# A change to a kernel

A Trainium2 kernel in Tile. Each change is traced through the code before it is run; then its result is given, and at the end why.

## The inputs

From the reference program:

~~~python
kernel_name = 'mk_seq_preln_d2_jaxref_r4_c1d18b'
~~~

The reference program's inputs, by name, type and shape:

~~~text
L0_attn_x: float32 [4, 1024, 256]
L0_attn_w_attn: float32 [256, 768]
L0_attn_b_attn: float32 [768]
L0_attn_w_proj: float32 [256, 256]
L0_attn_b_proj: float32 [256]
L0_ffn_router_w: float32 [256, 4]
L0_ffn_router_b: float32 [4]
L0_ffn_wq: float32 [4, 256, 256]
L0_ffn_bq: float32 [4, 256]
L0_ffn_wk: float32 [4, 256, 256]
L0_ffn_bk: float32 [4, 256]
L0_ffn_wv: float32 [4, 256, 256]
L0_ffn_bv: float32 [4, 256]
L0_ffn_wo: float32 [4, 256, 256]
L0_ffn_bo: float32 [4, 256]
L1_attn_Wq: float32 [256, 256]
L1_attn_Wk: float32 [256, 256]
L1_attn_Wv: float32 [256, 256]
L1_attn_Wo: float32 [256, 256]
L1_ffn_gate_w: float32 [256, 64]
L1_ffn_shared_gate_w: float32 [256, 1]
L1_ffn_shared_gate_up_w: float32 [256, 1024]
L1_ffn_shared_down_w: float32 [512, 256]
L1_ffn_expert_gate_up_w: float32 [64, 256, 256]
L1_ffn_expert_down_w: float32 [64, 128, 256]
~~~

## The kernel

This version passes the check below. Parts that the changes do not touch are left out, as marked.

~~~python
from contextlib import ExitStack
import numpy as np
import concourse.bass as bass
import concourse.tile as tile
from concourse import mybir
from concourse.masks import make_identity
from concourse._compat import with_exitstack
F32 = mybir.dt.float32
BF16 = mybir.dt.bfloat16
U32 = mybir.dt.uint32
I32 = mybir.dt.int32
AF = mybir.ActivationFunctionType
ALU = mybir.AluOpType
AX = mybir.AxisListType
PSUM = bass.MemoryType.PSUM
DRAM = bass.MemoryType.DRAM
P = 128
B, T, C = 4, 1024, 256
H, HD = 16, 16
VW = HD + 1
NG = 4
NT = T // P
NTOK = B * T
E0 = 4
E1, TOPK, CAP = 64, 8, 128
I1, IS = 128, 512
# ... lines 27 to 31 left out
XW = C + E1 + 1
NROW = NTOK + CAP
NSLOT = E1 * CAP
IN_ORDER = {getattr(mybir.EngineType, e) for e in ("PE", "DVE", "Activation")}
class Kernel:
    def __init__(self, ctx, tc, ins, out):
        self.tc, self.nc, self.ins, self.out = tc, tc.nc, ins, out
        nc = self.nc
        self.const = ctx.enter_context(tc.tile_pool(name="const", bufs=1))
        self.xpool = ctx.enter_context(tc.tile_pool(name="x", bufs=1))
        self.npool = ctx.enter_context(tc.tile_pool(name="xnT", bufs=2))
        self.small = ctx.enter_context(tc.tile_pool(name="small", bufs=2))
        self.sent = []
        self.x = []
        self.xnT_of = {}
        for b in range(B):
# ... lines 48 to 50 left out
            self.x.append(t)
        self.ident = self.const.tile([P, P], F32, tag="ident", name="ident")
        make_identity(nc, self.ident)
        self.z = self.const.tile([P, NTOK // P], F32, tag="z", name="z")
    def norm(self, b, ps, rows=None, pool=None):
        nc = self.nc
        x = self.x[b]
        mv = self.small.tile([P, NT, 2], F32, tag="mv", name="mv")
        for i in range(NT):
            st = self.small.tile([P, 6], F32, tag="st", name="st")
            nc.vector.bn_stats(st, x[:, i, :])
            nc.vector.bn_aggr(mv[:, i, :], st)
            if i == 3:
# ... lines 64 to 69 stand in the diff
        shift = self.small.tile([P, NT], F32, tag="shift", name="shift")
        nc.vector.scalar_tensor_tensor(shift, mv[:, :, 0], -1.0, rstd, ALU.mult, ALU.mult)
        xnT = (pool or self.npool).tile([P, 2, T], F32, tag="xnT", name="xnT")
        for h in range(2):
            if rows is None:
                part, here = self.new_rows(4), range(4)
            elif h == 0:
                part, here = rows, range(NT)
            else:
                here = ()
            for i in here:
                k = 4 * h + i
                nc.gpsimd.tensor_scalar(
                    part[:, i, 0:C], x[:, k, :], rstd[:, k : k + 1], shift[:, k : k + 1],
                    ALU.mult, ALU.add,
# ... lines 85 to 89 left out
            pt = ps.tile([P, 2, 4, P], F32, tag="s", name="pt")
            for q in range(4):
                for c in range(2):
                    nc.tensor.transpose(
                        pt[:, c, q, :], part[:, (4 * h if rows is not None else 0) + q, c * P : (c + 1) * P],
                        self.ident,
                    )
            nc.scalar.copy(
                xnT[:, :, h * 512 : (h + 1) * 512], pt.rearrange("p c q t -> p c (q t)")
            )
        self.xnT_of[b] = xnT
    def open_attention(self, ctx):
        tc, nc = self.tc, self.nc
        self.ps = ctx.enter_context(tc.tile_pool(name="ps", bufs=2, space=PSUM))
        self.ps_m = ctx.enter_context(tc.tile_pool(name="ps_m", bufs=3, space=PSUM))
        self.ps_av = ctx.enter_context(tc.tile_pool(name="ps_av", bufs=1, space=PSUM))
        self.qk = ctx.enter_context(tc.tile_pool(name="qk", bufs=3))
        self.pp = ctx.enter_context(tc.tile_pool(name="pp", bufs=6))
        self.p2 = ctx.enter_context(tc.tile_pool(name="p2", bufs=2))
        held = ctx.enter_context(tc.tile_pool(name="held", bufs=1))
        self.v_buf, self.mx_buf = [], []
        for k in range(2):
            v = held.tile([P, NT, H * VW + 32 - VW], F32, tag=f"v{k}", name=f"v{k}")
            nc.gpsimd.memset(v, 1.0)
            self.v_buf.append(v)
            m = held.tile([P, 4, 4, 32], F32, tag=f"mx{k}", name=f"mx{k}")
            nc.vector.memset(m, 0.0)
            self.mx_buf.append(m)
        self.n_v = self.n_mx = 0
        self.ident_b = held.tile([P, P], BF16, tag="ident_b", name="ident_b")
        nc.vector.tensor_copy(self.ident_b, self.ident)
        self.mask_kq = held.tile([P, P], BF16, tag="mask_kq", name="mask_kq")
        nc.gpsimd.memset(self.mask_kq, 0.0)
        nc.gpsimd.affine_select(
            self.mask_kq, self.mask_kq, pattern=[[1, P]], compare_op=ALU.is_ge, fill=NEG, base=0,
            channel_multiplier=-1,
        )
        self.mask = held.tile([P, P], F32, tag="mask", name="mask")
        nc.gpsimd.memset(self.mask, 0.0)
        nc.gpsimd.affine_select(
            self.mask, self.mask, pattern=[[-1, P]], compare_op=ALU.is_ge, fill=NEG, base=0,
            channel_multiplier=1,
# ... lines 132 to 135 left out
    def project(self, w, g, xnT, name, n=NT):
        nc = self.nc
        pt = self.ps.tile([P, 2, 512], F32, tag="s", name=name)
        for h in range((n + 3) // 4):
            wd = min(512, n * P - h * 512)
            for c in range(2):
                nc.tensor.matmul(
                    pt[:, h, 0:wd],
                    lhsT=w[:, c, g * P : (g + 1) * P],
                    rhs=xnT[:, c, h * 512 : h * 512 + wd],
# ... lines 146 to 149 left out
    def project_v(self, w, xnT, v, n=NT):
        nc = self.nc
        for h in range((n + 3) // 4):
            m = min(4, n - 4 * h)
            pt = self.ps.tile([P, 4, C], F32, tag="s", name="pv")
            for q in range(m):
                i = 4 * h + q
                for c in range(2):
                    nc.tensor.matmul(
                        pt[:, q, :],
                        lhsT=xnT[:, c, i * P : (i + 1) * P],
# ... lines 161 to 169 left out
    def out_bias(self, pool, tag, bv, bo, wo):
        nc = self.nc
        col = self.p2.tile([P, 2], F32, tag="bcol", name="bcol")
        nc.sync.dma_start(out=col, in_=bv.rearrange("o (c p) -> p (o c)", p=P))
        rep = self.p2.tile([P, 2, P], F32, tag="brep", name="brep", bufs=1)
        nc.vector.tensor_copy(rep, col.unsqueeze(2).to_broadcast([P, 2, P]))
        row = self.p2.tile([P, C], F32, tag="brow", name="brow", bufs=1)
        nc.sync.dma_start(out=row, in_=bo.to_broadcast([P, C]))
# ... lines 178 to 188 left out
    def units_of(self, job, causal):
# ... lines 190 to 193 left out
        for g in range(NG):
            for k, (at, w) in enumerate(halves):
                nq = w // P
                u = dict(job=job, g=g, k=k, q0=at, nq=nq, es={}, last=k == len(halves) - 1)
                parts = halves[: k + 1] if causal else halves
# ... lines 199 to 208 left out
    def max_width(self, u, step, causal):
        q, half, _ = step
# ... lines 211 to 225 left out
    def both(self, a, b, causal):
        nc = self.nc
        masks, after = [], []
# ... lines 229 to 286 left out
    def set_max(self, u):
# ... lines 288 to 301 left out
        part = u["qk"][0][:, u["q0"] : u["q0"] + nq * P]
# ... lines 303 to 349 left out
    def project_out(self, y, wo, give, n=NT):
        nc = self.nc
        yield
        for h in range((n + 3) // 4):
# ... lines 354 to 363 left out
            po = self.ps.tile([P, 4, C], F32, tag="s", name="po")
# ... lines 365 to 372 left out
    def add_to_x(self, b):
        def give(i, m, po):
            xs = self.x[b][:, i : i + m, :]
            self.nc.vector.tensor_tensor(xs, po, xs, ALU.add)
# ... lines 377 to 380 left out
    def _run_attention(self, jobs, causal):
        units = [u for job in jobs for u in self.units_of(job, causal)]
        ahead, behind, starts = [], [], {}
# ... lines 384 to 393 left out
        def begin(name, u, parts, now=False):
# ... lines 395 to 407 left out
        def divide(u):
            parts = self.divide(u)
# ... lines 410 to 428 left out
        held = []
        ended, divides, slow = [], [], []
        before = 0
# ... lines 432 to 444 left out
        for tick in range(len(ahead) + lead + 4):
# ... lines 446 to 462 left out
            if u is not None and not u["left"]:
                begin("set_max", u, self.set_max(u), True)
            while late and late[0][0] <= tick:
                _, u, kt, half = late.pop(0)
                if (u["g"], u["k"], kt, half) == (0, 0, u["kts"][0], 0):
                    settle(u["job"]["valued"])
                self.times_v(u, kt, half)
                if kt == u["kts"][-1] and half == 1:
# ... lines 471 to 473 left out
                    divides.append(u["divide"])
                    if u["g"] == NG - 1 and u["last"]:
                        begin("finish", u, finish(u))
                        ended.append(u["finish"])
            if b is not None and len(b[0]["es"][b[1][0]]) == 2:
                late += [(tick + 2 + h, b[0], b[1][0], h) for h in range(2)]
            for _ in range((len(running) + 3) // 4):
                parts = running.pop(0)
                if next(parts, self) is not self:
                    running.append(parts)
            if slow and next(slow[0], self) is self:
                slow.pop(0)
# ... lines 486 to 488 left out
        for parts in slow:
            settle(parts)
# ... lines 491 to 498 left out
    def layer0_attn(self):
        tc, nc, ins = self.tc, self.nc, self.ins
        wp, rp = self.w1, self.r1
        wq = self.load_w(wp, "wq", ins["a_wq"], 512)
        wk = self.load_w(wp, "wk", ins["a_wk"], 512)
        wv = self.load_w(wp, "wv", ins["a_wv"], C)
        wo = self.load_w(wp, "wo", ins["a_wo"], C)
# ... lines 506 to 509 left out
        nc.vector.tensor_scalar(bq, bq, 0.25, None, ALU.mult)
        bias = self.out_bias(rp, "a_bias", ins["a_bv"], ins["a_bo"], wo)
        kc = self.p2.tile([P, T], F32, tag="kc", name="kc")
# ... lines 513 to 515 left out
        for b in range(B):
            def prepare(job, b=b):
                yield from self.norm(b, self.ps, self.new_rows())
                job["xnT"] = self.xnT_of[b]
                self.add_bias(b, bias)
            def values(job):
                job["v"] = self.next_v()
                yield from self.project_v(wv, job["xnT"], job["v"])
            def make_qk(job, g):
                qa = self.qk.tile([P, T], F32, tag="qa", name="qa")
                ka = self.qk.tile([P, T], F32, tag="ka", name="ka")
                job["qk", g] = qa, ka
                pq = self.project(wq, g, job["xnT"], "pq")
# ... lines 529 to 532 left out
                pk = self.project(wk, g, job["xnT"], "pk")
                nc.vector.scalar_tensor_tensor(
                    ka, pk, bk[:, g : g + 1], kc, ALU.add, ALU.add
                )
                yield
            def finish(job, b=b):
                yield from self.project_out(job["y"], wo, self.add_to_x(b))
            jobs.append(dict(n=NT, prepare=prepare, make_qk=make_qk, values=values, finish=finish))
            jobs[b]["then"] = self.route0(b)
        self.run_attention(jobs, causal=True)
    def open_ffn(self, ctx):
        tc = self.tc
        self.r1 = ctx.enter_context(tc.tile_pool(name="r1", bufs=1))
        self.got = ctx.enter_context(tc.tile_pool(name="got", bufs=3))
        self.w1 = ctx.enter_context(tc.tile_pool(name="w1", bufs=2))
        dram = ctx.enter_context(tc.tile_pool(name="d1", bufs=1, space=DRAM))
        self.xc = [dram.tile([E0 * T, C], F32, tag=f"xc{b}", name=f"xc{b}") for b in range(B)]
# ... lines 550 to 552 left out
    def ffn_constants(self):
        nc, ins, rp, fp = self.nc, self.ins, self.r1, self.f1
# ... lines 555 to 557 left out
        nc.sync.dma_start(out=self.rb, in_=ins["r_b"].to_broadcast([P, E0]))
        self.tie = rp.tile([P, E0, E0], F32, tag="tie", name="tie")
        nc.gpsimd.memset(self.tie, 1.0)
        nc.gpsimd.affine_select(
            self.tie, self.tie, pattern=[[1, E0], [-1, E0]], compare_op=ALU.is_gt, fill=0.0, base=0,
            channel_multiplier=0,
        )
        self.f_bq = rp.tile([P, E0, NG], F32, tag="bq", name="bq")
        self.f_bk = rp.tile([P, E0, NG], F32, tag="bk", name="bk")
        nc.sync.dma_start(out=self.f_bq, in_=ins["f_bq"])
# ... lines 568 to 585 stand in the diff
        )
        self.base = rp.tile([P, E0], F32, tag="base", name="base")
        nc.gpsimd.iota(
            self.base, pattern=[[T, E0]], base=0, channel_multiplier=0,
            allow_small_or_imprecise_dtypes=True,
        )
        self.tiles = rp.tile([1, NT], F32, tag="tiles", name="tiles")
        nc.gpsimd.iota(
            self.tiles, pattern=[[P, NT]], base=0, channel_multiplier=0,
# ... lines 595 to 598 left out
    def route0(self, b):
        nc, rp, sm = self.nc, self.r1, self.small
        rows = self.new_rows()
        yield from self.norm(b, self.ps, rows)
        xnT = self.xnT_of[b]
# ... lines 604 to 607 left out
        for i in range(NT):
            for c in range(2):
                nc.tensor.matmul(
                    lg[:, i, :], lhsT=xnT[:, c, i * P : (i + 1) * P], rhs=self.rw[:, c, :],
# ... lines 612 to 614 left out
        nc.vector.tensor_tensor(pr, lg, self.rb.unsqueeze(1).to_broadcast([P, NT, E0]), ALU.add)
        yield from self.softmax(pr, pr, E0)
        square = [P, NT, E0, E0]
        of, other = pr.unsqueeze(3).to_broadcast(square), pr.unsqueeze(2).to_broadcast(square)
        gt = sm.tile(square, F32, tag="gt", name="gt")
        nc.vector.tensor_tensor(gt, other, of, ALU.is_gt)
        eq = sm.tile(square, F32, tag="eq", name="eq")
        nc.vector.tensor_tensor(eq, other, of, ALU.is_equal)
        nc.vector.tensor_tensor(eq, eq, self.tie.unsqueeze(1).to_broadcast(square), ALU.mult)
        nc.vector.tensor_tensor(gt, gt, eq, ALU.add)
        rank = sm.tile([P, NT, E0], F32, tag="rank", name="rank")
        nc.vector.tensor_reduce(rank, gt, AX.X, ALU.add)
# ... lines 627 to 630 left out
        for i in range(NT):
            nc.gpsimd.tensor_tensor(counts[:, i + 1, :], counts[:, i, :], mem[:, i, :], ALU.add)
# ... lines 633 to 651 left out
        nc.vector.tensor_tensor(
            more, cnt[0:1, :].unsqueeze(2).to_broadcast([1, E0, NT]),
            self.tiles.unsqueeze(1).to_broadcast([1, E0, NT]), ALU.is_gt,
        )
        nc.vector.tensor_reduce(self.n_of[:, b, :], more, AX.X, ALU.add)
        at = sm.tile([P, NT, E0], F32, tag="at", name="at")
        nc.vector.tensor_tensor(
            at, pc[:, 0:nb].rearrange("p (i e) -> p i e", e=E0),
            self.base.unsqueeze(1).to_broadcast([P, NT, E0]), ALU.add,
# ... lines 661 to 664 left out
        for k in range(2):
            for out, val in ((df, at), (wt, pr)):
                t = sm.tile([P, NT, E0], F32, tag="of_k", name="of_k")
                nc.vector.scalar_tensor_tensor(t, rank, float(k), val, ALU.is_equal, ALU.mult)
                nc.vector.tensor_reduce(out[:, :, k], t, AX.X, ALU.add)
# ... lines 670 to 672 left out
        for i in range(NT):
            for k in range(2):
                nc.vector.tensor_copy(dest[:, i, k : k + 1], df[:, i, k : k + 1])
                d = nc.gpsimd.indirect_dma_start(
                    out=self.xc[b][:, :],
                    out_offset=bass.IndirectOffsetOnAxis(ap=dest[:, i, k : k + 1], axis=0),
                    in_=rows[:, i, :], in_offset=None,
                )
                for o in sent:
                    self.tc.declare_no_dep(
                        d.ins, o.ins, reason="each token has its own places, and so its own rows"
                    )
                sent.append(d)
                yield
    def softmax(self, out, logits, n):
        nc = self.nc
# ... lines 689 to 694 stand in the diff
        nc.vector.reciprocal(m, m)
        nc.vector.tensor_tensor(out, out, m.unsqueeze(2).to_broadcast([P, NT, n]), ALU.mult)
    def layer0_ffn(self):
        tc, nc, ins = self.tc, self.nc, self.ins
        nf = self.small.tile([1, E0], F32, tag="nf", name="nmax")
        nc.vector.tensor_reduce(nf, self.n_of.rearrange("o b e -> o e b"), AX.X, ALU.max)
        n_tiles = self.r1.tile([1, E0], I32, tag="n", name="n")
        nc.vector.tensor_copy(n_tiles, nf)
        def load(e):
            wp = self.w1
            return dict(
                q=self.load_w(wp, "wq", ins["f_wq"][e], 512),
                k=self.load_w(wp, "wk", ins["f_wk"][e], 512),
                v=self.load_w(wp, "wv", ins["f_wv"][e], C),
                o=self.load_w(wp, "wo", ins["f_wo"][e], C),
            )
        w = load(0)
# ... lines 712 to 717 stand in the diff
            )
            for n in tc.Switch(count, NT + 1):
                jobs = [self.expert0(b, e, n, w, bias) for b in range(B)]
                if e == E0 - 1:
                    for b in range(B - 1):
                        jobs[b]["then"] = self.combine0(b)
                if n:
                    self.run_attention(jobs, causal=False)
                else:
                    for job in jobs:
                        for _ in job.get("then", ()):
                            pass
            w = following
    def expert0(self, b, e, n, w, bias):
        nc = self.nc
        cnt = self.routed[b]["cnt"]
        def prepare(job):
            rows = self.new_rows()
            nc.sync.dma_start(
                out=rows[:, 0:n],
                in_=self.xc[b][e * T : e * T + n * P, :].rearrange("(i p) c -> p i c", p=P),
            )
            kc = self.p2.tile([P, T], F32, tag="kc", name="kc")
            nc.gpsimd.iota(
                kc[:, 0 : n * P], pattern=[[1, n * P]], base=0, channel_multiplier=0,
# ... lines 743 to 745 left out
            nc.vector.tensor_scalar(
                kc[:, 0 : n * P], kc[:, 0 : n * P], cnt[:, e : e + 1], self.neg, ALU.is_ge, ALU.mult
# ... lines 748 to 750 left out
            xT = self.npool.tile([P, 2, T], F32, tag="xnT", name="xT")
            for h in range((n + 3) // 4):
                m = min(4, n - 4 * h)
                pt = self.ps.tile([P, 2, 4, P], F32, tag="s", name="pt")
# ... lines 755 to 764 left out
            job["xnT"] = xT
        def values(job):
            job["v"] = self.next_v()
            yield from self.project_v(w["v"], job["xnT"], job["v"], n)
        def make_qk(job, g):
            qa = self.qk.tile([P, T], F32, tag="qa", name="qa")
            ka = self.qk.tile([P, T], F32, tag="ka", name="ka")
            job["qk", g] = qa, ka
            pq = self.project(w["q"], g, job["xnT"], "pq", n)
# ... lines 774 to 777 left out
            pk = self.project(w["k"], g, job["xnT"], "pk", n)
            nc.vector.scalar_tensor_tensor(
                ka[:, 0 : n * P], pk, self.f_bk[:, e, g : g + 1], job["kc"][:, 0 : n * P],
                ALU.add, ALU.add
            )
            yield
        def give(i, m, po):
            os = self.pp.tile([P, 4, C], F32, tag="e", name="os")
            nc.vector.tensor_tensor(
                os[:, 0:m], po, bias.unsqueeze(1).to_broadcast([P, m, C]), ALU.add
            )
            r0 = e * T + i * P
            nc.gpsimd.dma_start(
                out=self.xc[b][r0 : r0 + m * P, :].rearrange("(i p) c -> p i c", p=P), in_=os[:, 0:m]
            )
        return dict(
            n=n, prepare=prepare, make_qk=make_qk, values=values,
            finish=lambda job: self.project_out(job["y"], w["o"], give, n),
        )
    def combine0(self, b):
# ... lines 798 to 801 left out
        def add():
            i, g = got.pop(0)
            xs = self.x[b][:, i, :]
            for k in range(2):
                nc.vector.scalar_tensor_tensor(
                    xs, g[:, k, :], r["wt"][:, i, k : k + 1], xs, ALU.mult, ALU.add
                )
        for i in range(NT):
            g = self.got.tile([P, 2, C], F32, tag="g", name="g")
            for k in range(2):
                at = self.small.tile([P, 1], U32, tag="at_k", name="at_k", bufs=4)
                nc.vector.tensor_copy(at, r["dest"][:, i, k : k + 1])
                nc.gpsimd.indirect_dma_start(
                    out=g[:, k, :], out_offset=None, in_=self.xc[b][:, :],
                    in_offset=bass.IndirectOffsetOnAxis(ap=at, axis=0),
                )
                yield
            got.append((i, g))
            if len(got) > 2:
                add()
        yield
        while got:
            add()
            yield
    def layer1_attn(self):
        tc, nc, ins = self.tc, self.nc, self.ins
        with tc.tile_pool(name="w2", bufs=1) as wp:
            self.rows = wp
# ... lines 830 to 835 left out
            cos = wp.tile([P, T], F32, tag="cos", name="cos")
            sin = wp.tile([P, T], F32, tag="sin", name="sin")
            one = wp.tile([P, 1], F32, tag="one", name="one")
# ... lines 839 to 842 left out
            for b in range(B):
                def prepare(job, b=b):
                    yield from self.norm(b, self.ps)
                    job["xnT"] = self.xnT_of[b]
                def values(job):
                    job["v"] = self.next_v()
                    yield from self.project_v(wv, job["xnT"], job["v"])
                def make_qk(job, g):
                    xnT = job["xnT"]
                    qa = self.qk.tile([P, T], F32, tag="qa", name="qa")
                    ka = self.qk.tile([P, T], F32, tag="ka", name="ka")
                    job["qk", g] = qa, ka
                    for a, w, ws in ((qa, wq, wqs), (ka, wk, wks)):
                        t = self.p2.tile([P, T], F32, tag="kc", name="rot")
                        pa = self.project(w, g, xnT, "pa")
                        if a is qa:
                            nc.vector.scalar_tensor_tensor(a, pa, 0.25, cos, ALU.mult, ALU.mult)
                        else:
                            nc.vector.scalar_tensor_tensor(a, pa, one, cos, ALU.add, ALU.mult)
                        yield
                        pb = self.project(ws, g, xnT, "pb")
                        nc.vector.scalar_tensor_tensor(
                            t, pb, 0.25 if a is qa else 1.0, sin, ALU.mult, ALU.mult
                        )
                        nc.gpsimd.tensor_tensor(a, a, t, ALU.add)
                        yield
                jobs.append(dict(
# ... lines 870 to 872 left out
                if b < B - 1:
                    jobs[b]["then"] = self.dispatch1(b)
            jobs[B - 1]["needs"] = self.combine0(B - 1)
            self.run_attention(jobs, causal=True)
    def open_moe(self, ctx):
        tc, nc, ins = self.tc, self.nc, self.ins
        wp = self.moe = ctx.enter_context(tc.tile_pool(name="m1", bufs=1))
        dram = ctx.enter_context(tc.tile_pool(name="dm", bufs=1, space=DRAM))
        self.xs = [
# ... lines 882 to 887 stand in the diff
            out=self.gw[:, :, 0:E1], in_=ins["g_w"].rearrange("(c p) e -> p c e", p=P)
        )
        nc.sync.dma_start(
            out=self.gw[:, :, E1 : E1 + 1], in_=ins["sg_w"].rearrange("(c p) e -> p c e", p=P)
        )
        self.before = wp.tile([P, P], F32, tag="before", name="before")
        nc.gpsimd.memset(self.before, 1.0)
        nc.gpsimd.affine_select(
            self.before, self.before, pattern=[[1, P]], compare_op=ALU.is_gt, fill=0.0, base=0,
            channel_multiplier=-1,
        )
        self.allones = wp.tile([P, P], F32, tag="allones", name="allones")
        nc.gpsimd.memset(self.allones, 1.0)
        self.first = wp.tile([P, E1], F32, tag="first", name="first")
        nc.gpsimd.iota(
            self.first, pattern=[[CAP, E1]], base=1, channel_multiplier=0,
            allow_small_or_imprecise_dtypes=True,
        )
        self.full = wp.tile([1, 1], I32, tag="full", name="full")
        self.counts = wp.tile([P, NT + 1, E1], F32, tag="counts", name="counts")
        nc.vector.memset(self.counts[:, NT, :], 0.0)
    def temporary(self, name):
# ... lines 910 to 931 stand in the diff
        yield
        yield from self.route1(b, rows, self.xnT_of[b], self.ps_m, self.temporary)
        if b == B - 2:
            self.sgu = self.xpool.tile([P, 2, 2 * IS], F32, tag="x0", name="sgu")
            nc.sync.dma_start(
                out=self.sgu, in_=self.ins["sgu_w"].rearrange("(c p) n -> p c n", p=P)
            )
            self.sdw = self.xpool.tile([P, IS // P, C], F32, tag="x1", name="sdw")
# ... lines 940 to 942 left out
            self.xn0 = self.xpool.tile([P, 2, T], F32, tag="x2", name="xn0")
            nc.sync.dma_start(out=self.xn0, in_=self.xn_d[0])
    def route1(self, b, rows, xnT, pm, temporary):
        nc, sm = self.nc, self.small
        nc.gpsimd.iota(
            rows[:, :, XW - 1], pattern=[[P, NT]], base=b * T, channel_multiplier=1,
# ... lines 949 to 951 left out
        for h in range(2):
            pl = pm.tile([P, 512], F32, tag="t", name="pl")
            lg = pl[:, 0 : 4 * (E1 + 1)].rearrange("p (i e) -> p i e", e=E1 + 1)
            for q in range(4):
                i = 4 * h + q
                for c in range(2):
                    nc.tensor.matmul(
                        lg[:, q, :], lhsT=xnT[:, c, i * P : (i + 1) * P], rhs=self.gw[:, c, :],
                        start=(c == 0), stop=(c == 1),
                    )
            nc.vector.tensor_copy(pr[:, 4 * h : 4 * h + 4, :], lg[:, :, 0:E1])
            nc.vector.tensor_copy(self.z[:, b * NT + 4 * h : b * NT + 4 * h + 4], lg[:, :, E1])
            yield
        yield
        m = sm.tile([P, NT], F32, tag="sm_m", name="sm_m")
# ... lines 967 to 972 stand in the diff
        nc.vector.tensor_reduce(m, pr, AX.X, ALU.add)
        nc.vector.reciprocal(m, m)
        nc.vector.tensor_tensor(pr, pr, m.unsqueeze(2).to_broadcast(wide), ALU.mult)
        yield
        mem = temporary("mem")
        v8 = sm.tile([P, NT, TOPK], F32, tag="v8", name="v8")
        for i in range(NT):
# ... lines 980 to 986 left out
        for i in range(NT):
            nc.gpsimd.tensor_tensor(counts[:, i + 1, :], counts[:, i, :], mem[:, i, :], ALU.add)
        total = sm.tile([P, NT], F32, tag="total", name="total")
        nc.vector.tensor_reduce(total, v8, AX.X, ALU.add)
        nc.vector.reciprocal(total, total)
        nc.vector.tensor_tensor(pr, pr, mem, ALU.mult)
        yield
        nc.vector.tensor_tensor(
            rows[:, :, C : C + E1], pr, total.unsqueeze(2).to_broadcast(wide), ALU.mult
# ... lines 996 to 1006 left out
        pce = pc.rearrange("p (i e) -> p i e", e=E1)
        nc.vector.scalar_tensor_tensor(mem, pce, float(CAP), mem, ALU.is_lt, ALU.mult)
        slot = temporary("slot")
        nc.vector.tensor_tensor(slot, pce, self.first.unsqueeze(1).to_broadcast(wide), ALU.add)
        nc.vector.tensor_tensor(slot, slot, mem, ALU.mult)
        yield
        last = b == B - 1
        none = sm.tile([P, NT, TOPK], F32, tag="none", name="none")
        nc.gpsimd.iota(
            none, pattern=[[P * TOPK, NT], [P, TOPK]],
            base=NSLOT + 1 + (0 if last else b * T * TOPK),
            channel_multiplier=1, allow_small_or_imprecise_dtypes=True,
        )
        s8 = sm.tile([P, NT, TOPK], F32, tag="s8", name="s8")
        for i in range(NT):
            nc.vector.max(s8[:, i, :], slot[:, i, :])
        lost = sm.tile([P, NT, TOPK], F32, tag="lost", name="lost")
        nc.vector.scalar_tensor_tensor(lost, s8, 0.5, none, ALU.is_lt, ALU.mult)
        nc.vector.tensor_tensor(lost, lost, s8, ALU.add)
        dest = sm.tile([P, NT, TOPK], U32, tag="dest", name="dest")
        yield
        if b == B - 2:
            pf = pm.tile([P, 512], F32, tag="t", name="pf")
            nc.tensor.matmul(
                pf[:, 0:E1], lhsT=self.allones, rhs=counts[:, NT, :], start=True, stop=True
            )
            least = sm.tile([P, 1], F32, tag="least", name="least")
            nc.vector.tensor_reduce(least, pf[:, 0:E1], AX.X, ALU.min)
            nc.vector.tensor_scalar(least, least, float(CAP), None, ALU.is_ge)
            nc.vector.tensor_copy(self.full, least[0:1, :])
        yield
        for i in range(NT):
            for k in range(TOPK):
                at = dest[:, i, k : k + 1]
                nc.vector.tensor_scalar(at, lost[:, i, k : k + 1], -1.0, None, ALU.add)
                d = nc.gpsimd.indirect_dma_start(
                    out=self.xs[int(last)][:, :],
                    out_offset=bass.IndirectOffsetOnAxis(ap=at, axis=0),
                    in_=rows[:, i, :], in_offset=None,
                )
                for o in self.sent:
                    self.tc.declare_no_dep(
                        d.ins, o.ins, reason="a slot is one token's; the rows behind are used once"
# ... lines 1050 to 1061 stand in the diff
                        pgu[:, k, :],
                        lhsT=self.sgu[:, c, k * IS + f * P : k * IS + (f + 1) * P],
                        rhs=xs[:, c, :],
# ... lines 1065 to 1076 stand in the diff
                    po[:, q, :], lhsT=act[:, f, q * P : (q + 1) * P],
                    rhs=self.sdw[:, f, :], start=(f == 0), stop=(f == IS // P - 1),
# ... lines 1079 to 1085 stand in the diff
        with ExitStack() as ctx:
# ... lines 1087 to 1136 stand in the diff
                yield
                pg = pm.tile([P, 512], F32, tag="t", name="pg")
                for i in range(NT):
                    for c in range(2):
                        nc.tensor.matmul(
                            pg[:, i : i + 1], lhsT=xnT[:, c, i * P : (i + 1) * P],
                            rhs=self.gw[:, c, E1 : E1 + 1], start=(c == 0), stop=(c == 1),
                        )
                nc.vector.tensor_copy(self.z[:, last * NT :], pg[:, 0:NT])
                yield
            def load_weights(e):
                gu = ep.tile([P, 2, 2 * I1], F32, tag="gu", name="gu")
                nc.sync.dma_start(out=gu, in_=ins["e_gu"][e].rearrange("(c p) f -> p c f", p=P))
                dn = ep.tile([P, C], F32, tag="dn", name="dn")
                nc.sync.dma_start(out=dn, in_=ins["e_dn"][e])
                weights[e] = gu, dn
            def load_tokens(e, xs):
# ... lines 1154 to 1160 stand in the diff
                for c in range(2):
                    nc.tensor.transpose(
                        pt[:, c * P : (c + 1) * P], xg[:, c * P : (c + 1) * P], self.ident
                    )
                xT = p4.tile([P, 2 * P], F32, tag="xT", name="xT")
                nc.scalar.copy(xT, pt[:, 0 : 2 * P])
                idx = p8.tile([P, 1], U32, tag="idx", name="idx")
                nc.vector.tensor_copy(idx, xg[:, XW - 1 : XW])
                yield
                ph = pm.tile([P, 512], F32, tag="t", name="ph")
                for c in range(2):
                    nc.tensor.matmul(
                        ph[:, 0 : 2 * I1], lhsT=xT[:, c * P : (c + 1) * P], rhs=gu[:, c, :],
                        start=(c == 0), stop=(c == 1),
                    )
                sl = p4.tile([P, I1], F32, tag="sle", name="sle")
                nc.scalar.activation(sl, ph[:, 0:I1], AF.Silu)
                ac = p4.tile([P, I1], F32, tag="ace", name="ace")
                nc.vector.tensor_tensor(ac, sl, ph[:, I1 : 2 * I1], ALU.mult)
                yield
                pa = pm.tile([P, 512], F32, tag="t", name="pa3")
                nc.tensor.transpose(pa[:, 0:P], ac, self.ident)
                aT = p4.tile([P, P], F32, tag="aT", name="aT")
                nc.scalar.copy(aT, pa[:, 0:P])
                yield
                po = pm.tile([P, 512], F32, tag="t", name="poe")
# ... lines 1187 to 1201 stand in the diff
                    load_weights(e)
                for step in range(E1 + 3):
                    if step + 3 < E1:
# ... lines 1205 to 1227 stand in the diff
            )
# ... lines 1229 to 1246 stand in the diff
    k = Kernel(ctx, tc, ins, out)
    k.open_moe(ctx)
    with ExitStack() as att:
        k.open_attention(att)
        k.open_ffn(att)
        with (
            tc.tile_pool(name="f1", bufs=1) as k.f1,
            tc.tile_pool(name="rows", bufs=2) as k.rows,
# ... lines 1255 to 1259 left out
def _strips(w):
    w = np.asarray(w)
    out = np.zeros((*w.shape[:-1], H, 32), w.dtype)
    out[..., :HD] = w.reshape(*w.shape[:-1], H, HD)
    return out.reshape(*w.shape[:-1], H * 32)
def _by_row(v, bias_row=None, max_row=0.0):
    v = v.reshape(H, 32).copy()
    if bias_row is not None:
        v[:, ROW_BIAS] = bias_row
    v[:, ROW_MAX] = max_row
    return np.ascontiguousarray(v.reshape(NG, P).T)
def _swapped(w):
    return w.reshape(w.shape[0], -1, 2)[:, :, ::-1].reshape(w.shape)
def _constants():
    row = np.arange(P) % 32
    pos = np.arange(T, dtype=np.float32)
    pos_rows = np.zeros((P, T), np.float32)
    pos_rows[row == ROW_BIAS] = pos
    pos_rows[row == ROW_MAX] = 1.0
    half = HD // 2
    inv = np.float32(10000.0) ** (-np.arange(0, half, dtype=np.float32) * np.float32(2.0) / np.float32(HD))
    ang = pos[None, :] * inv.astype(np.float32)[:, None]
    cos_rows = np.zeros((P, T), np.float32)
    sin_rows = np.zeros((P, T), np.float32)
# ... lines 1284 to 1292 left out
def _layout(i):
# ... lines 1294 to 1297 left out
    d = dict(
# ... lines 1299 to 1308 left out
        b_wq=_strips(n["L1_attn_Wq"].T), b_wqs=_strips(_swapped(n["L1_attn_Wq"].T)),
        b_wk=_strips(n["L1_attn_Wk"].T), b_wks=_strips(_swapped(n["L1_attn_Wk"].T)),
        b_wv=n["L1_attn_Wv"].T, b_wo=n["L1_attn_Wo"].T,
# ... lines 1312 to 1317 left out
def build(arrays):
    import concourse.bacc as bacc
    nc = bacc.Bacc("TRN2", target_bir_lowering=False, num_devices=1)
    ins = {
        k: nc.dram_tensor(f"in_{k}", a.shape, mybir.dt.from_np(a.dtype), kind="ExternalInput").ap()
        for k, a in arrays.items()
    }
    out = nc.dram_tensor("out_rows", (NROW, C), F32, kind="ExternalOutput").ap()
# ... lines 1326 to 1328 left out
def kernel(**inputs):
    from concourse.bass_utils import run_bass_kernel_spmd as _run
# ... lines 1331 to 1333 left out
    return r.results[0]["out_rows"][:NTOK].reshape(B, T, C)
~~~

## The check

Each version is built for the chip and then run in the instruction-level simulator with its race detector on. The run must end, and the outputs must be finite and agree with the reference within bounds. A version can fail by a data race, a semaphore race, a deadlock, NaN or inf, wrong values, a read of memory that it has not written, or a refusal by the build. The simulator fills memory that was never written with NaN and refuses most reads of bytes that still belong to an earlier tile. Tile gives a tile its slot at its first write; tiles of one tag take their slots in the order in which the code first writes them, while other ready work may be reordered; a deadlock over slots is found when the kernel is built.

## Change 1, to the kernel above

~~~diff
--- before.py
+++ after.py
@@ -64,6 +64,7 @@
                 yield
         rstd = self.small.tile([P, NT], F32, tag="rstd", name="rstd")
         nc.vector.tensor_scalar(rstd, mv[:, :, 1], EPS, None, ALU.add)
+        yield
         nc.scalar.activation(rstd, rstd, AF.Sqrt)
         yield
         nc.vector.reciprocal(rstd, rstd)
@@ -568,18 +569,14 @@
         nc.sync.dma_start(out=self.f_bk, in_=ins["f_bk"])
         nc.vector.tensor_scalar(self.f_bq, self.f_bq, 0.5, None, ALU.mult)
         self.n_of = rp.tile([1, B, E0], F32, tag="n_of", name="n_of")
-        empty = self.empty(fp)
+        empty = self.empty(fp, (B - 1) * T)
         zeros = empty[:, 0:C]
+        self.unfilled = empty
         for b in range(B):
             nc.sync.dma_start(
                 out=self.xc[b].rearrange("(i p) c -> p i c", p=P),
                 in_=zeros.unsqueeze(1).to_broadcast([P, E0 * NT, C]),
             )
-        nc.sync.dma_start(
-            out=self.xs[0][0:NSLOT, :].rearrange("(e p) c -> p e c", p=P),
-            in_=empty.unsqueeze(1).to_broadcast([P, E1, XW]),
-        )
-        nc.sync.dma_start(out=self.out[NTOK:NROW, :], in_=zeros)
         nc.gpsimd.affine_select(
             self.before, self.before, pattern=[[1, P]], compare_op=ALU.is_gt, fill=0.0, base=0,
             channel_multiplier=-1,
@@ -689,6 +686,7 @@
         m = self.small.tile([P, NT], F32, tag="sm_m", name="sm_m")
         nc.vector.tensor_reduce(m, logits, AX.X, ALU.max)
         nc.vector.tensor_tensor(out, logits, m.unsqueeze(2).to_broadcast([P, NT, n]), ALU.subtract)
+        yield
         nc.scalar.activation(out, out, AF.Exp)
         yield
         nc.vector.tensor_reduce(m, out, AX.X, ALU.add)
@@ -712,6 +710,18 @@
         for e in range(E0):
             bias = self.out_bias(self.f1, f"bias{e}", ins["f_bv"][e], ins["f_bo"][e], w["o"])
             following = load(e + 1) if e + 1 < E0 else None
+            if e == 0:
+                zeros = self.unfilled[:, 0:C]
+                nc.sync.dma_start(
+                    out=self.xs[0][0:NSLOT, :].rearrange("(e p) c -> p e c", p=P),
+                    in_=self.unfilled.unsqueeze(1).to_broadcast([P, E1, XW]),
+                )
+                nc.sync.dma_start(
+                    out=self.sums[1].rearrange("(i p) c -> p i c", p=P),
+                    in_=zeros.unsqueeze(1).to_broadcast([P, (B - 1) * NT + 1, C]),
+                )
+                nc.sync.dma_start(out=self.sums[0][(B - 1) * T :, :], in_=zeros)
+                nc.sync.dma_start(out=self.out[NTOK:NROW, :], in_=zeros)
             count = nc.values_load(
                 n_tiles[0:1, e : e + 1], min_val=0, max_val=NT,
                 skip_runtime_bounds_check_because="a sum of NT comparisons",
@@ -882,6 +892,9 @@
             dram.tile([NSLOT + n * T * TOPK, XW], F32, tag=f"xs{k}", name=f"xs{k}")
             for k, n in enumerate((B - 1, 1))
         ]
+        self.sums = [
+            dram.tile([(B - 1) * T + CAP, C], F32, tag=f"sum{k}", name=f"sum{k}") for k in range(2)
+        ]
         self.xn_d = [dram.tile([P, 2, T], F32, tag=f"xn{b}", name=f"xn{b}") for b in range(B - 1)]
         self.gw = wp.tile([P, 2, E1 + 1], F32, tag="gw", name="gw")
         nc.sync.dma_start(
@@ -910,22 +923,22 @@
         return self.got.tile([P, 2, C], F32, tag="g", name=name).rearrange(
             "p k c -> p (k c)"
         ).rearrange("p (i e) -> p i e", e=E1)
-    def empty(self, pool):
+    def empty(self, pool, spare):
         nc = self.nc
         empty = pool.tile([P, XW], F32, tag="empty", name="empty")
         nc.gpsimd.memset(empty, 0.0)
         nc.gpsimd.iota(
-            empty[:, XW - 1 : XW], pattern=[[0, 1]], base=NTOK, channel_multiplier=1,
+            empty[:, XW - 1 : XW], pattern=[[0, 1]], base=spare, channel_multiplier=1,
             allow_small_or_imprecise_dtypes=True,
         )
         return empty
-    def half(self, b, h):
+    def half(self, of, b, h):
         r0 = b * T + h * 512
-        return self.out[r0 : r0 + 512, :].rearrange("(q p) c -> p q c", p=P)
+        return of[r0 : r0 + 512, :].rearrange("(q p) c -> p q c", p=P)
     def dispatch1(self, b):
         nc = self.nc
         for h in range(2):
-            nc.sync.dma_start(out=self.half(b, h), in_=self.x[b][:, 4 * h : 4 * h + 4, :])
+            nc.sync.dma_start(out=self.half(self.sums[0], b, h), in_=self.x[b][:, 4 * h : 4 * h + 4, :])
         rows = self.rows.tile([P, NT, XW], F32, tag="rowsx", name="rowsx")
         yield from self.norm(b, self.ps, rows)
         nc.sync.dma_start(out=self.xn_d[b], in_=self.xnT_of[b])
@@ -967,6 +980,7 @@
         wide = [P, NT, E1]
         nc.vector.tensor_reduce(m, pr, AX.X, ALU.max)
         nc.vector.tensor_tensor(pr, pr, m.unsqueeze(2).to_broadcast(wide), ALU.subtract)
+        yield
         nc.scalar.activation(pr, pr, AF.Exp)
         yield
         yield
@@ -1050,12 +1064,11 @@
                     )
                 self.sent.append(d)
                 yield
-    def shared_half(self, b, h, xnT, os_pool, give):
-        nc, p2, ps = self.nc, self.p3, self.ps3
+    def shared_up(self, h, xnT, act):
+        nc = self.nc
         xs = xnT[:, :, h * 512 : (h + 1) * 512]
-        act = p2.tile([P, IS // P, 512], F32, tag="act", name="act")
         for f in range(IS // P):
-            pgu = ps.tile([P, 2, 512], F32, tag="s", name="pgu")
+            pgu = self.ps3.tile([P, 2, 512], F32, tag="s", name="pgu")
             for k in range(2):
                 for c in range(2):
                     nc.tensor.matmul(
@@ -1065,12 +1078,13 @@
                         start=(c == 0),
                         stop=(c == 1),
                     )
-            sl = p2.tile([P, 512], F32, tag="sl", name="sl")
+            sl = self.p3.tile([P, 512], F32, tag="sl", name="sl")
             nc.scalar.activation(sl, pgu[:, 0, :], AF.Silu)
             nc.vector.tensor_tensor(act[:, f, :], sl, pgu[:, 1, :], ALU.mult)
             yield
-        po = ps.tile([P, 4, C], F32, tag="s", name="po3")
-        os = p2.tile([P, 4, C], F32, tag="os", name="os")
+    def shared_down(self, b, h, act, sig, to, add):
+        nc = self.nc
+        po = self.ps3.tile([P, 4, C], F32, tag="s", name="po3")
         for q in range(4):
             for f in range(IS // P):
                 nc.tensor.matmul(
@@ -1079,7 +1093,12 @@
                 )
             if q == 1:
                 yield
-        give(b, h, po, os)
+        for q in range(4):
+            k = b * NT + 4 * h + q
+            nc.vector.scalar_tensor_tensor(
+                to[:, q, :], po[:, q, :], sig[:, k : k + 1], add[:, q, :], ALU.mult, ALU.add
+            )
+        d = nc.sync.dma_start(out=self.half(self.out, b, h), in_=to)
         yield
     def layer1_ffn(self):
         tc, nc, ins, out = self.tc, self.nc, self.ins, self.out
@@ -1087,50 +1106,47 @@
             ps = self.ps3 = ctx.enter_context(tc.tile_pool(name="ps3", bufs=2, space=PSUM))
             pm = ctx.enter_context(tc.tile_pool(name="ps3m", bufs=4, space=PSUM))
             wp = ctx.enter_context(tc.tile_pool(name="w3", bufs=1))
-            ep = ctx.enter_context(tc.tile_pool(name="e3", bufs=6))
-            p2 = self.p3 = ctx.enter_context(tc.tile_pool(name="p3", bufs=2))
+            ep = ctx.enter_context(tc.tile_pool(name="e3", bufs=4))
+            p2 = ctx.enter_context(tc.tile_pool(name="p3", bufs=4))
+            self.p3 = ctx.enter_context(tc.tile_pool(name="p3s", bufs=2))
             p4 = ctx.enter_context(tc.tile_pool(name="p4", bufs=4))
-            p8 = ctx.enter_context(tc.tile_pool(name="p8", bufs=8))
+            p8 = ctx.enter_context(tc.tile_pool(name="p8", bufs=6))
             xp = ctx.enter_context(tc.tile_pool(name="xnT3", bufs=2))
             rows = wp.tile([P, NT, XW], F32, tag="rowsx", name="rowsx")
             sig = wp.tile([P, NTOK // P], F32, tag="sig", name="sig")
             last = B - 1
-            adds, stores = [], []
-            def apart(a, others):
-                for o in others:
-                    tc.declare_no_dep(a.ins, o.ins, reason="no slot holds a token of this batch")
-            def gated(b, h, po, os):
-                for q in range(4):
-                    k = b * NT + 4 * h + q
-                    nc.vector.scalar_tensor_tensor(
-                        os[:, q, :], po[:, q, :], sig[:, k : k + 1], self.x[b][:, 4 * h + q, :],
-                        ALU.mult, ALU.add,
-                    )
-                d = nc.sync.dma_start(out=self.half(b, h), in_=os)
-                apart(d, adds)
-                stores.append(d)
-            def added(b, h, po, os):
-                k = b * NT + 4 * h
-                nc.vector.tensor_tensor(
-                    os, po, sig[:, k : k + 4].unsqueeze(2).to_broadcast([P, 4, C]), ALU.mult
-                )
-                nc.gpsimd.dma_start(out=self.half(b, h), in_=os, accum_op=ALU.add)
+            acts = ctx.enter_context(tc.tile_pool(name="acts", bufs=2 * (B - 1)))
+            held = []
+            def sum_tile():
+                return p2.tile([P, 4, C], F32, tag="sum", name="sum")
             def shared():
                 k = last * NT
                 nc.scalar.activation(sig[:, 0:k], self.z[:, 0:k], AF.Sigmoid)
-                for b in range(B):
-                    if b == 0:
-                        xnT = self.xn0
-                    elif b < last:
-                        xnT = ahead.pop(0)
-                    else:
-                        xnT = self.xnT_of[b]
+                xnT = self.xn0
+                for b in (0, last, *range(1, last)):
+                    if b == last:
                         nc.scalar.activation(sig[:, k : k + NT], self.z[:, k : k + NT], AF.Sigmoid)
+                        for h in range(2):
+                            act = wp.tile([P, IS // P, 512], F32, tag="act", name="act")
+                            yield from self.shared_up(h, self.xnT_of[b], act)
+                            x = self.x[b][:, 4 * h : 4 * h + 4, :]
+                            yield from self.shared_down(b, h, act, sig, sum_tile(), x)
+                        continue
                     if b + 1 < last:
-                        ahead.append(xp.tile([P, 2, T], F32, tag="xnT", name="xnT"))
-                        nc.sync.dma_start(out=ahead[-1], in_=self.xn_d[b + 1])
+                        after = xp.tile([P, 2, T], F32, tag="xnT", name="xnT")
+                        nc.sync.dma_start(out=after, in_=self.xn_d[b + 1])
                     for h in range(2):
-                        yield from self.shared_half(b, h, xnT, p2, gated if b == last else added)
+                        act = acts.tile([P, IS // P, 512], F32, tag="act", name="act")
+                        yield from self.shared_up(h, xnT, act)
+                        held.append((b, h, act))
+                    xnT = after
+            def together():
+                for b, h, act in held:
+                    parts = [sum_tile() for _ in self.sums]
+                    for part, of in zip(parts, self.sums):
+                        nc.sync.dma_start(out=part, in_=self.half(of, b, h))
+                    nc.gpsimd.tensor_tensor(parts[0], parts[0], parts[1], ALU.add)
+                    yield from self.shared_down(b, h, act, sig, parts[1], parts[0])
             def norm_last():
                 yield from self.norm(last, ps, rows)
                 xnT = self.xnT_of[last]
@@ -1154,7 +1170,7 @@
                 xg = ep.tile([P, XW], F32, tag="xg", name="xg")
                 nc.sync.dma_start(out=xg, in_=xs[e * CAP : (e + 1) * CAP, :])
                 tokens[e] = xg
-            def expert(e):
+            def expert(e, to):
                 gu, dn = weights.pop(e)
                 xg = tokens.pop(e)
                 pt = pm.tile([P, 512], F32, tag="t", name="pt3")
@@ -1187,15 +1203,13 @@
                 nc.tensor.matmul(po[:, 0:C], lhsT=aT, rhs=dn, start=True, stop=True)
                 ye = p8.tile([P, C], F32, tag="ye", name="ye")
                 nc.vector.tensor_scalar(ye, po[:, 0:C], xg[:, C + e : C + e + 1], None, ALU.mult)
-                d = nc.gpsimd.indirect_dma_start(
-                    out=out[:, :], out_offset=bass.IndirectOffsetOnAxis(ap=idx[:, 0:1], axis=0),
+                of = to[e % len(to)]
+                nc.gpsimd.indirect_dma_start(
+                    out=of[:, :], out_offset=bass.IndirectOffsetOnAxis(ap=idx[:, 0:1], axis=0),
                     in_=ye, in_offset=None, compute_op=ALU.add,
                 )
-                if adds is not None:
-                    apart(d, stores)
-                    adds.append(d)
-                yield
-            def experts(xs):
+                yield
+            def experts(xs, to):
                 live = []
                 for e in range(3):
                     load_tokens(e, xs)
@@ -1205,23 +1219,25 @@
                         load_tokens(step + 3, xs)
                         load_weights(step + 3)
                     if step < E1:
-                        live.append(expert(step))
+                        live.append(expert(step, to))
                     for parts in live:
                         next(parts)
                     if step >= 3:
                         live.pop(0)
                     yield
-            weights, tokens, ahead = {}, {}, []
+            weights, tokens = {}, {}
             with tc.manual_schedule(engines={mybir.EngineType.PE}):
-                rest, normed, steps = shared(), norm_last(), experts(self.xs[0])
+                rest, normed, steps = shared(), norm_last(), experts(self.xs[0], self.sums)
                 for k in range(4):
                     next(rest)
                 for k, _ in enumerate(steps):
-                    if k % 4 < 3:
+                    if k % 2 == 0 or k < 24:
                         next(rest, None)
                     next(normed, None)
                 for _ in rest:
                     pass
+                for _ in together():
+                    pass
             flag = nc.values_load(
                 self.full[0:1, 0:1], min_val=0, max_val=1,
                 skip_runtime_bounds_check_because="a comparison's result",
@@ -1229,18 +1245,17 @@
             for full in tc.Switch(flag, 2):
                 if full:
                     continue
-                adds = None
                 with tc.manual_schedule(engines={mybir.EngineType.PE}):
                     nc.sync.dma_start(
                         out=self.xs[1][0:NSLOT, :].rearrange("(e p) c -> p e c", p=P),
-                        in_=self.empty(wp).unsqueeze(1).to_broadcast([P, E1, XW]),
+                        in_=self.empty(wp, NTOK).unsqueeze(1).to_broadcast([P, E1, XW]),
                     )
                     def temporary(name):
-                        return p2.tile([P, NT, E1], F32, tag=name, name=name)
+                        return wp.tile([P, NT, E1], F32, tag=name, name=name)
                     self.sent = []
                     for _ in self.route1(last, rows, self.xnT_of[last], pm, temporary):
                         pass
-                    for _ in experts(self.xs[1]):
+                    for _ in experts(self.xs[1], [out]):
                         pass
 @with_exitstack
 def tile_kernel(ctx, tc, ins, out):
~~~

### Trace

1. The hunks in order:
- `norm`: a `yield` between the EPS add and Sqrt; tag `rstd`.
- `ffn_constants`: `empty(fp, (B - 1) * T)`, kept as `self.unfilled`; the fills of `xs[0]` and of the spare rows of `out` leave.
- `softmax`: a `yield` before Exp; tag `sm_m`.
- `layer0_ffn`: at `e == 0`, fills of `xs[0]`, all of `sums[1]`, the tail of `sums[0]`, and `out[NTOK:NROW]`.
- `open_moe`: two DRAM tiles `sum0`, `sum1` of [3200, 256].
- `empty`, `half`, `dispatch1`: spare base and target become arguments; x goes to `sums[0]`.
- `route1`: a `yield` before Exp.
- `shared_half` splits into `shared_up` and `shared_down`; `act` comes from the caller.
- `layer1_ffn`: pool depths, an `acts` pool of 6, batch order `(0, last, 1, 2)`, a new `together()`; `apart` and its declarations go.
- `expert`/`experts`: a target list `to`, indexed `e % len(to)`.
- The driver loop: `k % 2 == 0 or k < 24`, then `together()`.
- The Switch: `empty(wp, NTOK)`, temporaries from `wp`, target `[out]`.

2. Do the fills cover the new DRAM tiles? `sums[1]` has 3*1024 + 128 = 3200 rows. The broadcast has `(B - 1) * NT + 1` = 25 blocks of 128, which is 3200. `sums[0]` gets rows 0..3071 from `dispatch1` for b = 0, 1, 2 and rows 3072..3199 from the [128, 256] zeros. Empty slots carry index 3072 + p, at most 3199, inside the tile. Each byte has a writer before the adds.

3. Is `self.unfilled` alive at its new use? It comes from `fp = self.f1`, and `layer0_ffn` still allocates `out_bias(self.f1, ...)` two lines before the added block, so the pool is open. It is written by the memset and iota in `ffn_constants`. `self.xs` and `self.sums` exist since `open_moe`, which runs first. The fill of `xs[0]` is traced before `dispatch1` scatters in layer 1, so the tracked write-after-write holds.

4. Could accumulating DMAs collide? The Trainium skill's page on DMA says an accumulate reads its destination and writes it later, and a write between is lost, so the earlier semaphore must be awaited. The experts alternate: e = 0, 2, ..., 62 into `sums[0]`, e = 1, 3, ..., 63 into `sums[1]`. Two adds onto one tile touch the same tensor with no `declare_no_dep`, so the tracked dependency orders them; adds on different tiles share no bytes. The removed `apart` only removed exemptions. Within one DMA, filled slots name different tokens below 3072 and empty ones 3072 + p. No duplicate appears.

5. `together()` takes two `sum` tiles per half from four slots: half 0 takes slots 0 and 1, half 1 slots 2 and 3, and half 2 reuses 0 and 1 once the store of `parts[1]` and the reads of `parts[0]` end. `held` has three batches times two halves, 6 `act` tiles, equal to `2 * (B - 1)` = 6 buffers. The GpSimd add is SBUF only. `shared_down` reads PSUM once per VectorE instruction, a legal form. All close.

6. `xp` tiles: b = 0 loads `xn_d[1]`; b = 1 loads `xn_d[2]`; b = 2 loads none and uses that `after`. With two slots that fits.

7. The new batch order puts `last` second. It reads `self.z[:, k : k + NT]` with k = 24 and `self.xnT_of[3]`. Who has written those by then? The producer is `norm_last`, advanced only by `next(normed, None)`. Its writer line is `nc.vector.tensor_copy(self.z[:, last * NT :], pg[:, 0:NT])`. `route1` writes z columns 0..23 for b = 0, 1, 2; for batch 3 it runs only in the Switch, later.

8. Count the consumer. `shared_up` yields once per f, 4 per half, and batch 0 has two halves and no `shared_down`, so 8 yields. Four `next(rest)` run before the loop. In the loop k < 24 gives one each trip: trip 0 is the 5th, trip 3 the 8th, trip 4 the 9th. The 9th resumes after the last yield of batch 0, enters b = 3 and traces `nc.scalar.activation(sig[:, k : k + NT], self.z[:, k : k + NT], AF.Sigmoid)`.

9. Count the producer. In each trip `next(rest)` precedes `next(normed)`, so before the 9th `next(rest)` the producer has had 4 calls (trips 0 to 3). Call 1 stops at the `i == 3` yield. Call 2 stops at the added yield before Sqrt. Call 3 stops at the yield after Sqrt. Call 4 does the reciprocal and at best the rest of `norm`; any yield among the unprinted lines only delays it. Then `norm_last` itself has a `yield` before `pg`. The z copy is therefore in call 5 at the earliest, on trip 4 after `next(rest)`.

10. Does any line close that gap? Dependencies are recorded in traced order. The Sigmoid is traced before the copy, so the copy becomes a later write behind the read; nothing makes the read wait for it. `self.z` is created in `__init__` with no memset beside it, and the printed code initialises columns 24..31 nowhere. The old order met batch 3 after three batches of 2 * 6 yields, long after call 5. The Sigmoid reads 8 unwritten columns.

11. The same place touches `self.xnT_of[3]`. The key exists from layer 1 attention. If `norm` has further yields in the unprinted lines, trip 4 takes that older tile, whose values belong to x before attention. Whether it does rests on lines left out; the z read does not depend on them.

12. The remaining places. A middle trip, k = 20, is the 25th `next(rest)`: batch 3 took 2 * 6 = 12, so calls 9 to 20 were batch 3 and 21 onward batch 1. The last trip is k = 66, with rest already exhausted after 36 yields. In the Switch, `empty(wp, NTOK)` gives 4096 + p, at most 4223, inside NROW = 4224. The temporaries in `wp` are 2 KiB each; those named in print are asked for once.

13. Ranking. The Sigmoid on `z[:, 24:32]` on trip 4 precedes its first writer in traced order for every schedule that keeps that read-before-write dependency. Those bytes hold the never-written fill. The possible stale `xnT_of[3]` ranks behind it. The forecast is a failure first seen as a read of memory never written, with NaN as its other appearance.

Verdict before the run: it reads memory that it has not written, or goes out of bounds (chance of passing: 7 in 100).

### Result

The version read memory that it had not written, or went out of bounds.

~~~text
RuntimeError: Attempt to read data for sbuf tensor z_80 (id: 11) accessed memory that's uninitialized
~~~

## Trying a fix

Steps 7 to 10 found it: `z_80` is the tile `self.z`, and "uninitialized" fits columns 24 to 31, read by the Sigmoid on trip 4 before `norm_last` traces their copy. A repair must trace that producer first; draining `normed` at the read also settles step 11's `xnT_of[3]`.

~~~diff
--- before.py
+++ after.py
@@ -1126,4 +1126,6 @@
                 for b in (0, last, *range(1, last)):
                     if b == last:
+                        for _ in normed:
+                            pass
                         nc.scalar.activation(sig[:, k : k + NT], self.z[:, k : k + NT], AF.Sigmoid)
                         for h in range(2):
~~~

Whatever yields the left-out lines hold, the copy into `z` and the new `xnT_of[3]` now precede batch 3, and later `next(normed, None)` calls do nothing. No tile or pool is added. Batch 0 leaves no PSUM tile half written at the drain, so the fixed TensorE order should not deadlock. The remaining risk is a second fault in `together()`, the DRAM sums or the Switch, hidden by the early stop; their counts and bounds hold. Chance of passing: 87 in 100.

The patched version passed the check.

The run confirms that draining `normed` before the Sigmoid cures the fault; the patched version was not run on a chip. The order `(0, last, *range(1, last))` and the pace of the change stay. Given up is the step-by-step interleaving of what is left of `norm_last` with the expert steps from trip 4 on. A drain in the driver loop ahead of the ninth `next(rest)` would also serve. The check does not by itself settle step 11's stale `xnT_of[3]`.

## Why change 1 failed

The deciding rule comes from the code and the message: a read issued ahead of its first writer gets no dependency on it. Before the change, three batches of twelve yields stood ahead of batch 3. With `if k % 4 < 3:` its first call fell on trip 42, after 42 producer calls. That distance alone protected the read.

On a chip (not run), the gates of batch 3 would come from leftover bytes and enter the output through `shared_down`; nothing recomputes `sig`.

The trace in hindsight. The forecast was right, by the real cause. Steps 8 to 10 decided it and hold when recounted. Step 5 is false in "half 0 takes slots 0 and 1": batch 3 has already taken two `sum` tiles of the four, so counted in rotation half 0 takes slots 2 and 3. Its conclusion stands, since later tiles still wait for earlier ones. Step 9 allowed for unprinted yields, which could only delay the copy. Step 11's stale `xnT_of[3]` rested on left-out lines and the message does not settle it. The patched version does not have it, because the drain runs `norm` to its end before batch 3 looks the tile up. The first result confirms that columns 24 to 31 were not all written before the read.

To carry over. When work is reordered between Python generators stepped side by side, count each one's yields up to the first shared read, and check that the producer's write is issued before it.
